# A change to a kernel

A Trainium2 kernel in raw Bass. Each change is traced through the code before it is run; then its result is given, and at the end why.

## The inputs

From the reference program:

~~~python
kernel_name = 'mk_decoder_postln_d4_seqx_r4_945b3a'
~~~

The reference program's inputs, by name, type and shape:

~~~text
x: float32 [16, 128, 256]
ctx_1024: float32 [16, 128, 256]
L0_attn_qkv_w: float32 [256, 768]
L0_attn_qkv_b: float32 [768]
L0_attn_out_w: float32 [256, 256]
L0_attn_out_b: float32 [256]
L0_attn_proj: float32 [16, 16, 64]
L0_xattn_Wq: float32 [256, 256]
L0_xattn_Wk: float32 [256, 256]
L0_xattn_Wv: float32 [256, 256]
L0_ffn_ln1_w: float32 [256]
L0_ffn_ln1_b: float32 [256]
L0_ffn_in_proj_w: float32 [768, 256]
L0_ffn_in_proj_b: float32 [768]
L0_ffn_out_proj_w: float32 [256, 256]
L0_ffn_out_proj_b: float32 [256]
L0_ffn_ln2_w: float32 [256]
L0_ffn_ln2_b: float32 [256]
L0_ffn_router_w: float32 [8, 256]
L0_ffn_w1: float32 [8, 256, 512]
L0_ffn_w2: float32 [8, 512, 256]
L1_attn_norm_w: float32 [256]
L1_attn_Wq: float32 [256, 256]
L1_attn_Wk: float32 [256, 128]
L1_attn_Wv: float32 [256, 128]
L1_attn_Wo: float32 [256, 256]
L1_attn_gate: float32 []
L1_attn_log_temperature: float32 []
L1_xattn_w: float32 [1, 1, 256]
L1_xattn_u: float32 [1, 1, 256]
L1_ffn_wr: float32 [256]
L1_ffn_br: float32 []
L1_ffn_W1: float32 [8, 256, 1024]
L1_ffn_b1: float32 [8, 1024]
L1_ffn_W2: float32 [8, 1024, 256]
L1_ffn_b2: float32 [8, 256]
L2_attn_qkv_w: float32 [256, 768]
L2_attn_c1: float32 []
L2_attn_c2: float32 []
L2_attn_conv1_w: float32 [4, 1, 3]
L2_attn_gn_g: float32 [4]
L2_attn_gn_b: float32 [4]
L2_attn_conv2_w: float32 [1, 4, 3]
L2_attn_conv2_b: float32 [1]
L2_attn_ch_w1: float32 [256, 64]
L2_attn_ch_b1: float32 [64]
L2_attn_ch_w2: float32 [64, 256]
L2_attn_ch_b2: float32 [256]
L2_attn_proj_w: float32 [256, 256]
L2_attn_proj_b: float32 [256]
L2_xattn_Wq: float32 [256, 256]
L2_xattn_bq: float32 [256]
L2_xattn_Wk: float32 [256, 256]
L2_xattn_bk: float32 [256]
L2_xattn_Wv: float32 [256, 256]
L2_xattn_bv: float32 [256]
L2_xattn_Wo: float32 [256, 256]
L2_xattn_bo: float32 [256]
L2_ffn_router_w: float32 [8, 256]
L2_ffn_router_bias: float32 [8]
L2_ffn_sw1: float32 [256, 512]
L2_ffn_sw3: float32 [256, 512]
L2_ffn_sw2: float32 [512, 256]
L2_ffn_ew1: float32 [8, 256, 256]
L2_ffn_ew2: float32 [8, 256, 256]
L3_attn_in_proj_w: float32 [1024, 256]
L3_attn_conv_w: float32 [512, 1, 4]
L3_attn_conv_b: float32 [512]
L3_attn_x_proj_w: float32 [544, 512]
L3_attn_dt_proj_w: float32 [512, 512]
L3_attn_dt_proj_b: float32 [512]
L3_attn_A_log: float32 [512, 16]
L3_attn_D: float32 [512]
L3_attn_out_proj_w: float32 [256, 512]
L3_ffn_k0: bool [512, 1024]
L3_ffn_k1: bool [1024, 1024]
L3_ffn_k2: bool [1024, 256]
L3_ffn_s0: float32 []
L3_ffn_s1: float32 []
L3_ffn_s2: float32 []
~~~

## The kernel

This version passes the check below. Parts that the changes do not touch are left out, as marked.

~~~python
from contextlib import ExitStack
import concourse.bass as bass
from concourse import mybir
F32 = mybir.dt.float32
BF16 = mybir.dt.bfloat16
F32R = mybir.dt.float32r
I32 = mybir.dt.int32
U8 = mybir.dt.uint8
ALU = mybir.AluOpType
ACT = mybir.ActivationFunctionType
AX_X = mybir.AxisListType.X
P = 128
NB = 4
D = 256
FT = D // P
# ... lines 16 to 45 left out
class Net:
    def __init__(self, nc, cx, mid, params, cols, consts):
        self.nc, self.cx, self.params, self.cols = nc, cx, params, cols
        def sb(name, shape, dt=F32):
            return cx.enter_context(nc.sbuf_tensor(name, shape, dt))
# ... lines 51 to 68 left out
        self.before = sb("earlier_expert", [P, EXPERTS * EXPERTS])
        self.earlier = sb("earlier_token", [P, P], BF16)
# ... lines 71 to 77 left out
        self.psum = cx.enter_context(nc.psum_tensor("bank", [P, 8, 512], F32))
        self.banks = [self.psum[:, i, :] for i in range(8)]
# ... lines 80 to 82 left out
    def keep_running(self, pe, bank, n):
        for _ in range(n):
            pe.matmul(bank, self.identb[:], self.mates_q[:].rearrange("p a k -> p (a k)"), start=True, stop=True)
# ... lines 86 to 112 left out
def transposes(pe, net, src, banks, done, src_ready=None, before=0):
# ... lines 114 to 135 left out
    def __init__(self, net, signals, banks=(0, 1)):
        self.net, self.banks = net, banks
        self.var_ready, self.rstd_ready, self.x_ready, self.xT_in_psum = signals
    def run_dve(self, dve, chain, add, g=0):
        net, nc = self.net, self.net.nc
# ... lines 141 to 156 left out
        net, nc = self.net, self.net.nc
# ... lines 158 to 165 left out
        net = self.net
# ... lines 167 to 170 left out
def load_table(net, func, bias=0.0):
# ... lines 172 to 194 left out
        self.net, self.rstd_ready = net, rstd_ready
# ... lines 196 to 212 left out
def slots_act(net, to, src, func, u, own, bias=None):
# ... lines 214 to 225 left out
        self.net = net
# ... lines 227 to 232 left out
        net.stage = stage
# ... lines 234 to 241 left out
        net = self.net
# ... lines 243 to 256 left out
        net = self.net
# ... lines 258 to 283 left out
class Heads16:
# ... lines 285 to 287 left out
    def __init__(self, net, sub, signals, masked, scale, first, pieces, by_act, steps=STEPS, fill={}, ahead=None):
        self.STEPS, self.ahead = steps, ahead
        self.fill = fill
        self.net, self.masked, self.scale, self.first, self.pieces = net, masked, scale, first, pieces
# ... lines 292 to 358 left out
    def run_pe(self, pe, work):
        net, done = self.net, 0
# ... lines 361 to 377 left out
        for k in range(self.STEPS):
# ... lines 379 to 402 left out
            if ("max", k) in self.fill:
                self.wait_taken(pe, done - 1)
                net.keep_running(pe, net.banks[7], self.fill["max", k])
# ... lines 406 to 453 left out
        net, nc = self.net, self.net.nc
# ... lines 455 to 527 left out
        self.net = net
# ... lines 529 to 622 left out
        self.net, self.banks, self.by_act = net, banks, by_act
# ... lines 624 to 643 left out
def l0_attn(net, prefetch):
# ... lines 645 to 662 left out
    with ExitStack() as sub:
# ... lines 664 to 682 left out
        with nc.Block() as block:
# ... lines 684 to 693 left out
            def _(pe):
# ... lines 695 to 725 left out
                def fill(name, n):
                    side.wait_room(pe, name)
                    net.keep_running(pe, side.bank(name), n)
# ... lines 729 to 966 left out
                def take(src, kind, g, i):
                    return nc.vector.tensor_scalar(heads.v_heads(g, i),
                                                   src.rearrange("p (b h d) -> p b h d", b=2, h=NH),
                                                   0.0, None, ALU.max)
                def rest(k):
                    wkv.pieces_dve(dve, chain, k)
                    n = k - 2
                    if 0 <= n < SEQUENCES:
                        dve.wait_ge(added, n + 1)
                        norms.take(chain, n, net.x_all[:, n, :])
                        if n % NB == NB - 1:
                            norms.root(chain, n // NB)
                dve.wait_ge(net.ready["l0_xattn"], 16)
                heads.run_dve(dve, chain, take, rest)
                dve.wait_ge(x_ready, last)
                for n in range(last, SEQUENCES):
                    norms.normalise(nc.vector, dve.wait_ge, n, net.x_all[:, n, :], net.x_all[:, n, :], x_ready)
            @block.gpsimd
            def _(pool):
                heads.run_pool()
                for n in range(SEQUENCES):
                    wkv.product_pool(pool, n)
                    pool.wait_ge(heads.context_ready, n + 1)
                    x = net.x_all[:, n, :]
                    nc.gpsimd.tensor_tensor(x, x, heads.context[:, n % NB, :], ALU.add).then_inc(added, 1)
                    if n > NB:
                        norms.normalise(nc.gpsimd, pool.wait_ge, n - 5, net.x_all[:, n - 5, :],
                                        net.x_all[:, n - 5, :], x_ready)
                norms.normalise(nc.gpsimd, pool.wait_ge, last - 1, net.x_all[:, last - 1, :],
                                net.x_all[:, last - 1, :], x_ready)
    net.end_sublayer()
def l0_ffn_attention(net, prefetch):
    nc = net.nc
    w = net.weights("l0_ffn_attention")
    wq, wk, wv, wo = (tiles(w[n], FT) for n in ("wq", "wk", "wv", "wo"))
    with ExitStack() as sub:
        sig = net.signals(26)
        h_root, h_ready, xb_ready, x1_ready, base_ready, rstd_ready, x_ready, dve_steps = sig[14:22]
        shifted_ready, weighed = sig[22:24]
        router = tiles(net.weights("l0_ffn_experts")["router"], FT)
        net.weights("l0_ffn_attention")
        route = net.routing
        route.begin(sig[24:26])
        table_ready = net.signals(27)[26]
        def pieces(k):
            g, b = divmod(k, NB)
            turned = [("h", g + 2, i) for i in range(2)] if b == 3 and g + 2 < GROUPS else []
            return output_beside(k) + project_beside(k) + turned + route_beside(k)
        first = [("h", 0, 0), ("h", 0, 1)] + FIRST_PIECES + [("h", 1, 0), ("h", 1, 1)]
        heads = Heads16(net, sub, sig[:14], True, DH ** -0.5, first, pieces,
                        lambda name: name[0] in "kq" or name[0] in "hcx" and name[2] == 0, ROUTED_STEPS)
        sb = net.scratch(sub)
        mx, total = sb("logit_max", [P, SEQUENCES]), sb("exp_sum", [P, SEQUENCES])
        prob, chosen, ranks = (sb(n, [P, NB, EXPERTS]) for n in ("prob", "chosen", "ranks"))
        greater, equal = (sb(n, [P, NB, EXPERTS, EXPERTS], BF16) for n in ("greater", "equal"))
        key_rows = net.ctx_room[0][:].rearrange("p b d -> p (b d)")[:, 0:T]
        before, after = Norms(net, sb, "h", h_root), Norms(net, sb, "x", rstd_ready)
        cT = tiles(net.r[:].rearrange("p b d -> p (b d)"), FT)
        normed = net.normed_all
        last = NB * (GROUPS - 1)
        with nc.Block() as block:
            @block.sync
            def _(sp):
                prefetch(sp)
                sp.wait_ge(table_ready, 1)
                load_first_tiles(sp, net, "l0_ffn_experts")
            @block.tensor
            def _(pe):
                pe.wait_ge(net.ready["l0_ffn_attention"], 16)
                def turn(out, src, g, f):
                    for b in range(NB):
                        mm = pe.transpose(out[:, seq(b)], src[:, b, f * P:(f + 1) * P], net.ident[:])
                    return mm
                def work(out, kind, g, i, parts):
                    xT = net.xT_all[:, g, :, :]
                    if kind in "hx":
                        pe.wait_ge(h_ready if kind == "h" else x_ready, NB * (g + 1))
                        return turn(out, normed[:, NB * g:NB * (g + 1), :], g, i)
                    if kind == "c":
                        pe.wait_ge(heads.context_ready, NB * (g + 1))
# ... lines 1047 to 1052 stand in the diff
                        return project(pe, out, wq, xT, i, of=parts)
                    if kind == "logits":
                        if g == 0:
                            pe.wait_ge(net.ready["l0_ffn_experts"], 16)
                        heads.wait_taken(pe, heads.number["x", g, 1])
                        return logits_pe(pe, out, xT, router)
                    if kind == "keys":
                        heads.wait_taken(pe, heads.number["logits", g, 0])
                        return turn_logits_pe(pe, net, out, key_rows)
                    if kind == "count":
                        return route.count_pe(pe, out, of_group(g))
                    if kind == "y" and i == 0:
                        heads.wait_taken(pe, heads.number["c", g, 1])
                    for b in (2 * i + part for part in parts):
# ... lines 1067 to 1072 stand in the diff
                load_table(net, ACT.Exp)
                act.wait_ge(net.ready["l0_ffn_attention"], 16)
                def take(src, kind, g, i):
                    if kind == "k":
                        return heads.take_slots(heads.kT[g % 2], src, ACT.Identity, i, w["own"], w["bk"])
                    if kind == "q":
                        return heads.take_slots(heads.qT[g % 2], src, ACT.Identity, i, w["own"], w["bq"])
                    if kind == "c":
                        return nc.scalar.copy(cT[:, 0, :], src)
                    ln = "ln1" if kind == "h" else "ln2"
                    return nc.scalar.activation(net.xT_all[:, g, 0, :], src, ACT.Identity,
                                                scale=w[ln + "_w"][:, 0:1], bias=w[ln + "_b"][:, 0:1])
                def rest(k):
                    for g in routed_in(k - 1, "shift"):
                        act.wait_ge(shifted_ready, g + 1)
                        nc.scalar.activation(prob[:], prob[:], ACT.Exp).then_inc(weighed, 1)
                heads.run_act(act, take, rest)
            @block.vector
            def _(dve):
                chain = Chain(dve, dve_steps)
                def take(src, kind, g, i):
                    if kind == "v":
                        bias = w["bv"].rearrange("p (h d) -> p h d", h=NH).unsqueeze(1)
                        return nc.vector.tensor_tensor(heads.v_heads(g, i),
                                                       src.rearrange("p (b h d) -> p b h d", b=2, h=NH),
                                                       bias.broadcast_to([P, 2, NH, DH]), ALU.add)
                    if kind == "y":
                        x1 = normed[:, NB * g + 2 * i:NB * g + 2 * i + 2, :]
                        dve.wait_ge(xb_ready, g + 1)
                        return nc.vector.tensor_tensor(x1, x1, src.rearrange("p (b d) -> p b d", b=2), ALU.add)
                    if kind == "c":
                        return nc.vector.tensor_copy(cT[:, 1, :], src)
                    if kind == "logits":
                        return nc.vector.tensor_copy(key_rows[0:EXPERTS, :], src[0:EXPERTS, :])
                    if kind == "keys":
                        return nc.vector.tensor_copy(prob[:].rearrange("p b e -> p (b e)"), src[:, 0:NB * EXPERTS])
                    if kind == "count":
                        return route.take_dve(src, of_group(g))
                    ln = "ln1" if kind == "h" else "ln2"
                    return nc.vector.tensor_scalar(net.xT_all[:, g, 1, :], src, w[ln + "_w"][:, 1:2],
                                                   w[ln + "_b"][:, 1:2], ALU.mult, ALU.add)
                def shift(g):
                    heads.wait_taken(dve, heads.number["keys", g, 0])
                    chain(nc.vector.reduce_max(mx[:, of_group(g)], prob[:], AX_X))
                    nc.vector.tensor_tensor(prob[:], prob[:], mx[:, of_group(g)].unsqueeze(2).broadcast_to(
                        [P, NB, EXPERTS]), ALU.subtract).then_inc(shifted_ready, 1)
                def choose(g):
                    of, tt = of_group(g), nc.vector.tensor_tensor
                    dve.wait_ge(weighed, g + 1)
                    chain(nc.vector.reduce_sum(total[:, of], prob[:], AX_X))
                    chain(nc.vector.reciprocal(total[:, of], total[:, of]))
                    chain(tt(prob[:], prob[:], total[:, of].unsqueeze(2).broadcast_to([P, NB, EXPERTS]), ALU.mult))
                    ranks_dve(net, chain, prob[:], greater[:], equal[:])
                def mark(g):
                    of, tt = of_group(g), nc.vector.tensor_tensor
                    mark_dve(net, chain, chosen[:], greater[:], equal[:], ranks[:])
                    chain(tt(route.gates[:, of, :], prob[:], chosen[:], ALU.mult))
                    chain(nc.vector.tensor_copy(route.mask[:, of, :], chosen[:]))
                    route.sofar_dve(chain, of)
                def place(g):
                    heads.wait_taken(dve, heads.number["count", g, 0])
                    route.slots_dve(chain, of_group(g))
                    if g == GROUPS - 1:
                        route.table_dve(chain)
                        nc.vector.engine_nop().then_inc(table_ready, 1)
                def first_norm(g):
                    dve.wait_ge(net.x_back[0][g], 16 * NB)
                    for n in range(NB * g, NB * (g + 1)):
                        before.take(chain, n, net.x_all[:, n, :])
                    before.root(chain, g)
                def rest(k):
                    g, b = divmod(k, NB)
                    if b == 0 and g + 2 < GROUPS:
                        first_norm(g + 2)
                    for of in routed_in(k, "shift"):
                        shift(of)
                    if b == 2 and 1 <= g <= GROUPS:
                        dve.wait_ge(heads.taken_dve, heads.dve_upto[heads.number["y", g - 1, 1]])
                        nc.vector.engine_nop().then_inc(x1_ready, 1)
                        for n in range(NB * (g - 1), NB * g):
# ... lines 1153 to 1171 left out
            def _(pool):
                tt = nc.gpsimd.tensor_tensor
                def with_bias(g):
                    heads.wait_taken(pool, heads.number["h", g, 1])
                    pool.wait_ge(net.x_back[0][g], 16 * NB)
# ... lines 1177 to 1233 left out
        self.net, self.top_k, self.cols = net, top_k, EXPERT_COLS[name]
# ... lines 1235 to 1274 left out
        out, before = from_tile(self.sofar[:, r - 1, :], 0)
        pe.matmul(out, ones, before, start=True, stop=False)
# ... lines 1277 to 1314 left out
        net, nc = self.net, self.net.nc
# ... lines 1316 to 1338 left out
        net, nc = self.net, self.net.nc
# ... lines 1340 to 1366 left out
    both, biases = rooms[0]
# ... lines 1368 to 1388 left out
    def __init__(self, net, sub, name, signals, routing, n_hidden, func, rooms, scale=None, bias=False):
        top_k = routing.top_k
        self.net, self.name, self.top_k, self.n, self.func = net, name, top_k, n_hidden, func
# ... lines 1392 to 1420 left out
        room, both = self.w[self.room_of(t)], 2 * self.n * D
# ... lines 1422 to 1439 left out
        net = self.net
# ... lines 1441 to 1479 left out
        net, units = self.net, self.n // self.per_bank
# ... lines 1481 to 1531 left out
        net, units, per = self.net, self.n // self.per_bank, self.per_bank
# ... lines 1533 to 1548 left out
        net, nc = self.net, self.net.nc
# ... lines 1550 to 1579 left out
        self.net, self.slot_no, self.weight, self.rows = net, slot_no, weight, rows
# ... lines 1581 to 1586 left out
        net, nc = self.net, self.net.nc
# ... lines 1588 to 1610 left out
        self.net = net
# ... lines 1612 to 1675 left out
    net.homes = homes
# ... lines 1677 to 1683 left out
        self.net, self.rstd_ready = net, rstd_ready
# ... lines 1685 to 1726 left out
def l1_attn(net, prefetch):
# ... lines 1728 to 1730 left out
    with ExitStack() as sub:
# ... lines 1732 to 1766 left out
        with nc.Block() as block:
# ... lines 1768 to 1994 left out
            def _(dve):
                chain = Chain(dve, dve_steps)
                tt, ts, stt = nc.vector.tensor_tensor, nc.vector.tensor_scalar, nc.vector.scalar_tensor_tensor
                def arrive(g):
                    dve.wait_ge(net.x_back[1][g], 16)
# ... lines 2000 to 2169 left out
def l2_attn(net, prefetch):
# ... lines 2171 to 2173 left out
    c1, c2, conv2_b = w["c1"], w["c2"], w["conv2_b"]
    ROWS = slice(0, CT_)
    with ExitStack() as sub:
        sb = net.scratch(sub)
        ahead = net.ahead = Ahead(net, sb, net.signals(48)[42:])
        products = [sb(f"products{i}", [P, D]) for i in range(2)]
        qstats, qmv = sb("qk_stats", [P, SEQUENCES, 2, 6]), sb("qk_mean_var", [P, SEQUENCES, 2, 2])
        cov = sb("covariance", [P, SEQUENCES])
        num, den, tmp = (sb(n, [P, SEQUENCES]) for n in ("numerator", "denominator", "partial"))
        base = sb("attn_base", [P, CONV, SEQUENCES])
        rows_in = sb("rows", [CT_, P + 2])
        h, hh = sb("conv1", [CT_, P]), sb("conv1_less_mean", [CT_, P])
        act_in = sb("conv2_input", [CT_, P + 2])
        z = sb("conv2", [CT_, P])
        one = {n: sb(n, [CT_, 1]) for n in ("row_sum", "group_mean", "square_sum", "group_var", "scale", "room")}
        final, weight_rows = sb("final", [SEQUENCES, P]), sb("weight_rows", [SEQUENCES, P])
        total = sb("exp_sum", [SEQUENCES, 1])
        weights = sb("token_weights", [P, SEQUENCES])
        mean = sb("feature_sums", [P, FT, SEQUENCES])
        ch_h, ch = sb("channel_hidden", [64, SEQUENCES]), sb("channel_weights", [P, FT, SEQUENCES])
        vT = sb("weighted_vT", [P, GROUPS, FT, T])
        (qk_in_psum, base_ready, rows_in_psum, rows_ready, sum_ready, mean_in_psum, centred_ready, squares_ready,
         var_in_psum, scale_ready, relu_ready, z_ready, z_in_psum, final_ready, tanh_ready, exp_ready, weight_ready,
         weights_in_psum, weights_taken, v_in_psum, fmean_ready, ch1_in_psum, ch1_ready, ch2_in_psum, ch_ready,
         vT_ready, y_ready, biased, dve_steps, zeros_ready, qk_taken, summed, rstd_ready, x_ready, xT_in_psum,
         turned) = net.signals(36)
        in_var_ready, in_root_ready, in_shift_ready, in_ready, inT_in_psum, inT_taken = net.signals(42)[36:]
        norms, arriving = Norms(net, sb, "out", rstd_ready), Norms(net, sb, "in", in_root_ready)
        in_shift = sb("in_shift", [P, SEQUENCES])
        rows = sb("rows_of_experts", [P, SEQUENCES, D])
        arrival = Arrival(net, net.routing.slot_no, [], lambda k, n: rows[:, n, :])
        QK, V, SMALL, CHANNEL = (2, 3, 4, 5), (6, 7), 0, 1
        TURN = (SMALL, CHANNEL)
        small, channel = net.banks[SMALL], net.banks[CHANNEL]
        def y_of(n):
            return half(net, QK[2 * (n // NB % 2):], n % NB)
        with nc.Block() as block:
            @block.sync
            def _(sp):
                prefetch(sp)
            @block.tensor
            def _(pe):
                def turn_arrived(g):
                    pe.wait_ge(in_ready, NB * (g + 1))
                    if g:
                        pe.wait_ge(inT_taken, FT * g)
                    for f in range(FT):
                        for b in range(NB):
                            mm = pe.transpose(net.banks[TURN[f]][:, seq(b)],
                                              net.x_all[:, NB * g + b, f * P:(f + 1) * P], net.ident[:])
                        mm.then_inc(inT_in_psum, 1)
                def queries_and_keys(g):
                    pe.wait_ge(net.ready["l2_attn"], 16)
                    pe.wait_ge(inT_taken, FT * (g + 1))
                    for b in range(NB):
                        if g:
                            pe.wait_ge(qk_taken, NB * (g - 1) + b + 1)
                        project_tokens(pe, net.banks[QK[b]][:], net.xT_all[:, g, :, :], b, wqk).then_inc(qk_in_psum, 1)
                def values(g):
                    for m in range(FT):
                        if g:
                            pe.wait_ge(vT_ready, NB * FT * (g - 1) + NB * (m + 1))
                        else:
                            pe.wait_ge(ahead.v_taken, 4)
                        project(pe, net.banks[V[m]][:], wv, net.xT_all[:, g, :, :], m).then_inc(v_in_psum, 1)
                def output(g):
                    pe.wait_ge(vT_ready, NB * FT * (g + 1))
                    pe.wait_ge(qk_taken, SEQUENCES)
                    for b in range(NB):
                        if g >= 2 and b % 2 == 0:
                            pe.wait_ge(summed, NB * (g - 2) + b + 2)
                        project_tokens(pe, y_of(NB * g + b), vT[:, g, :, :], b, wo).then_inc(y_ready, 1)
                def turn(g):
                    pe.wait_ge(x_ready, NB * (g + 1))
                    if g:
                        pe.wait_ge(turned, FT * g)
                    for f in range(FT):
                        for b in range(NB):
                            mm = pe.transpose(net.banks[TURN[f]][:, seq(b)],
                                              net.x_all[:, NB * g + b, f * P:(f + 1) * P], net.ident[:])
# ... lines 2254 to 2259 stand in the diff
                        pe.wait_ge(ahead.v_taken, 2)
                    queries_and_keys(g)
                pe.wait_ge(fmean_ready, FT * SEQUENCES)
                for f in range(FT):
                    mm = pe.matmul(channel[0:64, 0:SEQUENCES], ch_w1[:, f, :], mean[:, f, :],
                                   start=f == 0, stop=f == FT - 1)
                mm.then_inc(ch1_in_psum, 1)
                values(0)
                pe.wait_ge(ch1_ready, 1)
                for f in range(FT):
# ... lines 2270 to 2275 stand in the diff
                pe.wait_ge(sum_ready, 1)
                pe.wait_ge(rows_ready, 1)
                pe.matmul(small[ROWS, 0:1], w["groups"][ROWS, 0:CT_], one["row_sum"][:],
                          start=True, stop=True).then_inc(mean_in_psum, 1)
                pe.wait_ge(squares_ready, 1)
                pe.wait_ge(centred_ready, 1)
                pe.matmul(small[ROWS, 1:2], w["groups"][ROWS, 0:CT_], one["square_sum"][:],
                          start=True, stop=True).then_inc(var_in_psum, 1)
                values(1)
                pe.wait_ge(z_ready, 1)
                pe.matmul(small[0:SEQUENCES, 0:P], w["channels"][ROWS, 0:SEQUENCES], z[:],
                          start=True, stop=True).then_inc(z_in_psum, 1)
                output(0)
                pe.wait_ge(weight_ready, 1)
                pe.transpose(small[:, 0:SEQUENCES], weight_rows[:],
                             net.ident[0:SEQUENCES, 0:SEQUENCES]).then_inc(weights_in_psum, 1)
                output(1)
# ... lines 2293 to 2298 stand in the diff
                turn(1)
                output(3)
                turn(2)
                def bank_free(i):
                    pe.wait_ge(vT_ready, NB * FT * (GROUPS - 1) + NB * (i + 1))
                pe.wait_ge(turned, FT)
                ahead.queries_pe(pe, bank_free)
                turn(3)
            @block.scalar
            def _(act):
                def arrive(g):
                    of = slice(NB * g, NB * (g + 1))
                    act.wait_ge(in_var_ready, g + 1)
                    nc.scalar.activation(arriving.rstd[:, of], arriving.room[:, of], ACT.Sqrt).then_inc(in_root_ready, 1)
                    act.wait_ge(in_shift_ready, g + 1)
                    for n in range(NB * g, NB * (g + 1)):
                        nc.scalar.activation(net.x_all[:, n, :], net.x_all[:, n, :], ACT.Identity,
                                             scale=arriving.rstd[:, n:n + 1],
                                             bias=in_shift[:, n:n + 1]).then_inc(in_ready, 1)
                    for f in range(FT):
                        act.wait_ge(inT_in_psum, FT * g + f + 1)
                        nc.scalar.copy(net.xT_all[:, g, f, :], net.banks[TURN[f]][:]).then_inc(inT_taken, 1)
                def feature_means(g):
                    act.wait_ge(inT_taken, FT * (g + 1))
                    for f in range(FT):
                        for b in range(NB):
                            n = NB * g + b
                            nc.scalar.activation(vT[:, g, f, seq(b)], net.xT_all[:, g, f, seq(b)], ACT.Identity,
                                                 accum_out=mean[:, f, n:n + 1]).then_inc(fmean_ready, 1)
                load_table(net, ACT.Sqrt)
                for g in range(2):
                    ahead.keys_act(act, g)
                for g in range(GROUPS):
                    arrive(g)
                    feature_means(g)
                load_table(net, ACT.Sigmoid)
                def take_values(g):
                    for m in range(FT):
                        act.wait_ge(v_in_psum, FT * g + m + 1)
                        for b in range(NB):
                            n = NB * g + b
                            nc.scalar.activation(vT[:, g, m, seq(b)], net.banks[V[m]][:, seq(b)], ACT.Copy,
                                                 scale=ch[:, m, n:n + 1]).then_inc(vT_ready, 1)
                def take_turned(g):
                    for f in range(FT):
                        act.wait_ge(xT_in_psum, FT * g + f + 1)
                        nc.scalar.copy(net.xT_all[:, g, f, :], net.banks[TURN[f]][:]).then_inc(turned, 1)
                act.wait_ge(net.ready["l2_attn"], 16)
                act.wait_ge(ch1_in_psum, 1)
                nc.scalar.activation(ch_h[:], channel[0:64, 0:SEQUENCES], ACT.Relu, scale=1.0 / P,
                                     bias=w["ch_b1"][0:64, 0:1]).then_inc(ch1_ready, 1)
                act.wait_ge(ch2_in_psum, 1)
                for f in range(FT):
                    nc.scalar.activation(ch[:, f, :], channel[:, f * SEQUENCES:(f + 1) * SEQUENCES], ACT.Sigmoid,
                                         bias=w["ch_b2"][:, f:f + 1]).then_inc(ch_ready, 1)
                load_table(net, ACT.Exp)
                act.wait_ge(ch_ready, FT)
                take_values(0)
                act.wait_ge(scale_ready, 1)
                act.wait_ge(zeros_ready, 1)
                nc.scalar.activation(act_in[:, 1:P + 1], hh[:], ACT.Relu, scale=one["scale"][:, 0:1],
                                     bias=w["gn_b"][ROWS, 0:1]).then_inc(relu_ready, 1)
                act.wait_ge(final_ready, 1)
                nc.scalar.activation(final[:], final[:], ACT.Tanh, scale=0.5).then_inc(tanh_ready, 1)
                act.wait_ge(tanh_ready, 1)
                nc.scalar.activation(weight_rows[:], final[:], ACT.Exp, scale=0.5,
                                     accum_out=total[:]).then_inc(exp_ready, 1)
                take_values(1)
                take_values(2)
                take_turned(0)
                take_values(3)
                take_turned(1)
                take_turned(2)
                ahead.queries_act(act)
                take_turned(GROUPS - 1)
            @block.vector
            def _(dve):
                chain = Chain(dve, dve_steps)
                tt, ts, stt = nc.vector.tensor_tensor, nc.vector.tensor_scalar, nc.vector.scalar_tensor_tensor
                def arrive(g):
# ... lines 2379 to 2437 left out
                nc.vector.tensor_copy(rows_in[:, 1:P + 1], small[ROWS, 0:P]).then_inc(rows_ready, 1)
# ... lines 2439 to 2447 left out
                chain(ts(one["group_mean"][:], small[ROWS, 0:1], 1.0 / (2 * P), None, ALU.mult))
# ... lines 2449 to 2453 left out
                chain(ts(one["group_var"][:], small[ROWS, 1:2], 1.0 / (2 * P), EPS, ALU.mult, ALU.add))
# ... lines 2455 to 2463 left out
                stt(out=final[:], in0=small[0:SEQUENCES, 0:P], scalar=conv2_b[0:SEQUENCES, 0:1],
# ... lines 2465 to 2469 left out
                nc.vector.tensor_copy(weights[:], small[:, 0:SEQUENCES]).then_inc(weights_taken, 1)
# ... lines 2471 to 2797 left out
        self.net, (self.in_psum, self.steps) = net, signals
# ... lines 2799 to 2814 left out
        net = self.net
# ... lines 2816 to 2819 left out
        net = self.net
# ... lines 2821 to 2832 left out
def l3_decoder(net, prefetch):
# ... lines 2834 to 2861 left out
    with ExitStack() as sub:
# ... lines 2863 to 2888 left out
        net.turn_next = False
        done_w_in = w["w_in"]
        full = [done_w_in[:, i * T:(i + 1) * T] for i in range(3)]
        small = {}
        def small_room(name, shape):
# ... lines 2894 to 2896 left out
            at = small.get("used", ffn_at)
            small["used"] = at + n
# ... lines 2899 to 2938 left out
        def gate_by_z(engine, wait, g, m, sums=DT_):
# ... lines 2940 to 2948 left out
        with nc.Block() as block:
            @block.tensor
            def _(pe):
# ... lines 2952 to 3149 left out
                net.keep_running(pe, net.banks[SUMS[0]], 15)
# ... lines 3151 to 3700 left out
def decoder(nc, x, ctx, out, params, cols, consts):
    with ExitStack() as cx:
        mid = ExitStack()
        net = Net(nc, cx, mid, params, cols, consts)
# ... lines 3705 to 3712 left out
        net.ready = {s: cx.enter_context(nc.semaphore(f"{s}_weights_ready")) for s in SUBLAYERS}
        net.ctx_ready = [cx.enter_context(nc.semaphore(f"ctx{i}_ready")) for i in range(2)]
        net.scattered = cx.enter_context(nc.semaphore("rows_scattered"))
        net.gathered = [cx.enter_context(nc.semaphore(f"rows_gathered{g}")) for g in range(GROUPS)]
        net.rows_moved = 0
        net.rows_landed = [0] * GROUPS
        net.first_rows = [cx.enter_context(nc.semaphore(f"first_rows{b}")) for b in range(NB)]
        net.first_landed = 0
        net.first_weights = cx.enter_context(nc.semaphore("first_tiles_weights"))
        net.behind_rows = cx.enter_context(nc.semaphore("weights_behind_first_rows"))
        net.rows_ahead = [cx.enter_context(nc.semaphore(f"rows_ahead{t}")) for t in range(ROWS_AHEAD_OF_BLOCK)]
        net.slots_zeroed = cx.enter_context(nc.semaphore("slots_zeroed"))
        x_stored = [cx.enter_context(nc.semaphore(f"x_stored{i}")) for i in range(2)]
        net.wkv_stored = cx.enter_context(nc.semaphore("wkv_stored"))
        net.x_back = [[cx.enter_context(nc.semaphore(f"x_back{i}_group{g}")) for g in range(GROUPS)]
# ... lines 3728 to 3730 left out
        net.wkv = nc.dram_tensor("context_quotients", [GROUPS, P, FT * T], F32).ap()
        net.c_rows = nc.dram_tensor("state_outputs", [GROUPS, STATES, T], F32).ap()
        net.slots_dram = nc.dram_tensor("expert_slots", [EXPERTS * ROWS + SPARE_ROWS, D], F32).ap()
# ... lines 3734 to 3751 left out
        def load_across(sp):
            sp.wait_ge(x_stored[0], 16 * GROUPS)
            for n in range(SEQUENCES):
                sp.dma_start(net.x_all[:, n, :], across_rows(between[0], n)).then_inc(net.x_back[0][n // NB], 16)
# ... lines 3756 to 3758 left out
        def load_groups(sp):
            sp.wait_ge(x_stored[1], 16 * SEQUENCES)
            for g in range(GROUPS):
                sp.dma_start(net.x_all[:, g * NB:(g + 1) * NB, :], group_rows(between[1], g)).then_inc(
                    net.x_back[1][g], 16)
# ... lines 3764 to 3767 left out
        net.zero_slots, net.load_ctx = zero_slots, load_ctx
        net.store_group, net.store_across, net.store_out = store_group, store_across, store_out
        net.load_groups, net.load_weights = load_groups, load_weights
# ... lines 3771 to 4025 left out
        "before": np.tile(np.tril(np.ones((EXPERTS, EXPERTS), np.float32), -1).reshape(1, -1), (P, 1)),
# ... lines 4027 to 4036 left out
~~~

## The check

Each version is built for the chip and then run in the instruction-level simulator with its race detector on. The run must end, and the outputs must be finite and agree with the reference within bounds. A version can fail by a data race, a semaphore race, a deadlock, NaN or inf, wrong values, a read of memory that it has not written, or a refusal by the build. The simulator fills memory that was never written with NaN and refuses most reads of bytes that still belong to an earlier tile.

## Change 1, to the kernel above

~~~diff
--- before.py
+++ after.py
@@ -1047,6 +1047,8 @@
                         return turn(out, heads.context, g, i)
                     if kind == "k":
                         if i == 0:
+                            if g == 0:
+                                net.keep_running(pe, out, 8)
                             heads.wait_taken(pe, heads.number["h", g, 1])
                         return project(pe, out, wk, xT, i, of=parts)
                     if kind == "q":
@@ -1067,6 +1069,8 @@
                         to = out[:, (b % 2) * D:(b % 2 + 1) * D]
                         mm = project_tokens(pe, to, cT, b, wo) if kind == "y" else project_tokens(pe, to, xT, b, wv)
                     return mm
+                pe.wait_ge(net.x_back[0][0], 16 * NB)
+                net.keep_running(pe, net.banks[4], 10)
                 heads.run_pe(pe, work)
             @block.scalar
             def _(act):
@@ -2254,6 +2258,8 @@
                         mm.then_inc(xT_in_psum, 1)
                 ahead.run_pe(pe)
                 for g in range(GROUPS):
+                    if g in (0, 1):
+                        net.keep_running(pe, net.banks[V[0]] if g else net.banks[TURN[0]], 12)
                     turn_arrived(g)
                     if g == 0:
                         pe.wait_ge(ahead.k_taken, 4)
@@ -2270,6 +2276,7 @@
                     mm = pe.matmul(channel[:, f * SEQUENCES:(f + 1) * SEQUENCES], w["ch_w2"][0:64, f * P:(f + 1) * P],
                                    ch_h[:], start=True, stop=True)
                 mm.then_inc(ch2_in_psum, 1)
+                net.keep_running(pe, small, 14)
                 pe.wait_ge(base_ready, 1)
                 pe.transpose(small[ROWS, 0:P], base[:].rearrange("p c b -> p (c b)"),
                              net.ident[:]).then_inc(rows_in_psum, 1)
@@ -2293,6 +2300,7 @@
                 values(2)
                 pe.wait_ge(weights_taken, 1)
                 pe.wait_ge(ch_ready, FT)
+                net.keep_running(pe, small, 14)
                 turn(0)
                 output(2)
                 values(3)
~~~

### Trace

1. The diff, hunk by hunk.
 - Hunk 1: in `l0_ffn_attention`, piece ("k", 0, 0) gets 8 filler matmuls into `out`, ahead of its `wait_taken`.
 - Hunk 2: the PE there waits `net.x_back[0][0]` at 16 * NB = 64, then sends 10 fillers into bank 4 before `heads.run_pe`.
 - Hunk 3: in `l2_attn`, 12 fillers precede `turn_arrived(g)`: bank `TURN[0]` = 0 at g=0, bank `V[0]` = 6 at g=1.
 - Hunk 4: 14 fillers into `small` (bank 0) after `ch2_in_psum`.
 - Hunk 5: 14 fillers into `small` after the waits on `weights_taken` and `ch_ready`.

2. The operands. `pe.matmul(bank, self.identb[:], ... mates_q ..., start=True, stop=True)` is an existing helper, already called on `net.banks[7]`, so bank-shaped outputs are legal. Each filler overwrites rather than adds, and increments nothing. The main question at each site is whether another engine may still read that bank.

3. Hunk 1. Does a filler destroy useful data in `out`? The projection into `out` follows on the same PE queue, and the Trainium skill's TensorE page says matmuls start and complete in program order. The projection therefore lands last. `out` is handed over by `Heads16.run_pe`, whose bank wait and division into `parts` are left out. A second call for the same piece would erase the first part; no printed line shows one.

4. Hunk 2. Can the wait hang? `load_across` sends four DMAs of 16 per group, so group 0 reaches 64, the count `first_norm` already awaits on DVE. The loads wait on `x_stored[0]`, not on this block's matmuls. Bank 4 belongs to no piece of this block before `heads.run_pe`; the preceding sublayer has gone through its `nc.Block` and `end_sublayer`, whose bodies are not printed. No fault is shown.

5. Hunk 4. Bank 0 was last filled by `turn_arrived(3)`, f=0, and read by ACT's `nc.scalar.copy(... net.banks[TURN[f]][:]).then_inc(inT_taken, 1)`. `queries_and_keys(3)` waited `inT_taken` at 2 * 4 = 8, so that read is over. The ch2 results sit in bank 1. The next real write, the `base` transpose, follows on the PE. The bank is free here.

6. Hunk 5. The last reader of `small` is DVE's `tensor_copy(weights[:], small[:, 0:SEQUENCES]).then_inc(weights_taken, 1)`, and `pe.wait_ge(weights_taken, 1)` stands before the fillers. `turn(0)` then overwrites the bank and signals. This closes.

7. Hunk 3, g=0. `ahead.run_pe(pe)` has just issued the Ahead keys and values, drained by other engines. Before the change, the first write to bank 0 was in `turn_arrived(0)`, behind `pe.wait_ge(in_ready, 4)`. ACT raises `in_ready` in `arrive(0)`, after `ahead.keys_act(act, 0)` and `(act, 1)` in its queue. That wait thus also covered any key read of bank 0 by ACT. The fillers now precede it, and precede `k_taken`. Does Ahead use bank 0? Its bank list is left out, but four keys and four values match banks 0-3 and 4-7: the writes of banks 2-5 wait `k_taken` 4 and `v_taken` 2, and banks 6, 7 wait `v_taken` 4. This is a strong suspicion, not a printed fact.

8. Hunk 3, g=1. The PE has passed `in_ready` 4, `k_taken` 4, `v_taken` 2, the weights, and `inT_taken` 2. Bank 6 is the first bank of `values`, and its g=0 trip requires `pe.wait_ge(ahead.v_taken, 4)`. That `values(0)` call comes after all four trips of the loop. The filler writes bank 6 with only `v_taken` 2 in hand. Could DVE's order supply the other two? `in_ready` depends on `in_shift_ready`, but whether all four values are taken before that shift lies in lines left out; separate thresholds 2 and 4 suggest a staged drain.

9. What an early write does. The PSUM page of the Trainium skill says a TensorE write against a ScalarE or VectorE read in one bank × quadrant collides, and the hardware does not arbitrate. A filler spans a whole bank, so it would meet a pending key or value read. Wrong values would follow from the same overlap, but the unordered access is met first.

10. Weighing. Hunks 4 and 5 are ordered by printed waits; hunks 1 and 2 look sound. Hunk 3 writes bank 6 ahead of the `v_taken` 4 that guards it, and bank 0 ahead of `in_ready`. The forecast is a PSUM race in `l2_attn`, with residual doubt because Ahead's bank list and the DVE order are unprinted.

Verdict before the run: it fails with a data race (chance of passing: 32 in 100).

### Result

The version failed with a data race.

~~~text
PsumBankConflict: PSUM bank conflict (core 0): PE WRITE(bank) and the earlier DVE READ(bank) both use PSUM bank 6, partitions 0-31, and nothing orders them: the earlier instruction is DVE instruction #1543 and engine PE is only synchronized with DVE instructions through #1542.
Prior Instruction I-13796 : DVE TensorTensor wait:S[signal43]>=5 out=[dt.float32@l2_attn0_ahead_values_and_one_set:[[2048, 128], [32, 32], [1, 16]]] in=[dt.float32@bank_set+3072:[[4096, 128], [1, 512]], dt.float32@weights0_set+2060:[[7388, 128], [0, 2], [1, 256]]] op=AluOpType.add  update:S[signal45]++1
Current Instruction I-13338 :  PE Matmult out=[dt.float32@bank_set+3072:[[4096, 128], [1, 512]]] in=[dt.bfloat16@strangers_of_q_set:[[512, 128], [1, 512]], dt.bfloat16@identity_bf16_set:[[128, 128], [1, 128]]] start_tensor_calc=True stop_tensor_calc=True tile_size=(128, 128) tile_position=(0, 0) 
~~~

## Trying a fix

Step 8 found this: PE's Matmult I-13338, the g=1 filler on bank 6, is unordered with DVE #1543, the TensorTensor reading that bank; PE's waits reach #1542. A repair needs a drained bank: `inT_taken` 2 already frees `TURN[0]`, without an earlier `v_taken` 4 wait.

~~~diff
--- before.py
+++ after.py
@@ -2260,5 +2260,5 @@
                 for g in range(GROUPS):
                     if g in (0, 1):
-                        net.keep_running(pe, net.banks[V[0]] if g else net.banks[TURN[0]], 12)
+                        net.keep_running(pe, net.banks[TURN[0]], 12)
                     turn_arrived(g)
                     if g == 0:
~~~

At g=1 the PE has passed `inT_taken` 2 in `queries_and_keys(0)`, so ACT's copies of banks 0 and 1 are over; `turn_arrived(1)` then overwrites bank 0. No wait or count is added, hence no new deadlock. The g=0 fillers in bank 0 ran before the reported conflict and were not reported, which makes step 7's suspicion unlikely. Printed waits cover both `small` sites; a hidden later fault remains a small risk. Chance of passing: 91 in 100.

The patched version passed the check.

The pass confirms that bank 0 is free for the fillers at both g=0 and g=1 in this schedule; the patched version was not run on a chip. What frees it at g=0 stands in lines left out. The patch cures the fault: all 12 fillers at g=1 remain, with no wait added, and only the choice of bank 6 is given up. The other four hunks passed only together with this one, none tested alone.

## Why change 1 failed

What protected bank 6 before the change is `pe.wait_ge(ahead.v_taken, 4)` in `values(0)`, which runs after the loop over the groups, ahead of the first projection into `V[0]`.

The rule is on the PSUM page of the Trainium skill: two engines on one bank × quadrant at once raise `PSUM_COLLISION`, with no arbitration. If the accesses overlap, a run on a chip could end with an error status and probably wrong values. If a filler lands before the DVE read, the value in bank 6 is lost without a collision. Neither was run.

The trace in hindsight. The forecast was right, and step 8 decided it. The message settles that step's open question: DVE's order does not supply the remaining read.

Step 7's suspicion about bank 0 at g=0 rested on the left-out bank list. The patched version keeps that filler, still ahead of `in_ready`, and passes; so it is no fault the check finds.

Step 10 places both fillers of hunk 3 correctly; only the one in bank 6 is the fault that the check reports. Steps 3 and 4 rested partly on left-out lines; the patched version keeps those fillers.

To carry over. When filler matmuls are placed into a PSUM bank ahead of its normal use, find the last access to that bank by another engine and check that a wait which covers it stands before the filler, not only before the later real write.
